# A change to a kernel

A Trainium2 kernel in Tile. Each change is traced through the code before it is run; then its result is given, and at the end why.

## The inputs

The reference program's inputs, by name, type and shape:

~~~text
x: float32 [2708, 512]
adj: float32 [2708, 2708]
L1_gnn_Wks: float32 [8, 512, 64]
L1_gnn_Wqs: float32 [8, 512, 64]
L1_gnn_Wvs: float32 [8, 512, 64]
L1_gnn_Wo: float32 [8, 64, 512]
L2_gnn_W1: float32 [512, 512]
L2_gnn_b1: float32 [512]
L2_gnn_W3: float32 [512, 512]
L2_gnn_b3: float32 [512]
L2_gnn_Wf: float32 [512, 512]
L2_gnn_bf: float32 [512]
L3_gnn_W: float32 [512, 512]
L3_gnn_b: float32 [512]
~~~

## The kernel

This version passes the check below. Parts that the changes do not touch are left out, as marked.

~~~python
from contextlib import ExitStack
from functools import partial
import concourse.bass as bass
import concourse.tile as tile
from concourse import mybir
from concourse.masks import make_identity
from concourse._compat import with_exitstack
FP = mybir.dt.float32
FR = mybir.dt.float32r
BF = mybir.dt.bfloat16
HF = mybir.dt.float16
U32 = mybir.dt.uint32
U8 = mybir.dt.uint8
I32 = mybir.dt.int32
AF = mybir.ActivationFunctionType
ALU = mybir.AluOpType
AX = mybir.AxisListType
PSUM = bass.MemoryType.PSUM
DRAM = bass.MemoryType.DRAM
P = 128
LN_EPS = 1e-5
NORM_EPS = 1e-12
MASK_SCALE = 1e16
SCORE_MAX = 1e8
SHIFT = 4096.0
UP = 1.0 + 2.0**-13
EPS12 = 2.0**-12
DENSE = 6
LEAD = 3
CHUNKS = (0, 10, 9, 8, 7, 7, 7, 7, 6, 6, 6, 6, 6, 6, 6, 5, 6, 5, 5, 5, 5, 2)
# ... lines 31 to 50 left out
):
    nc = tc.nc
    N, D = x.shape
    H, _, DK = wk_d.shape
    NT = (N + P - 1) // P
    NFULL = N // P
    TAIL = N - NFULL * P
    NCD = D // P
    BLK = 512
    NB = (N + BLK - 1) // BLK
    UNIT = 4
    assert N % UNIT == 0
    NCH = 8 * ((max(CHUNKS) + 7) // 8)
    NCA = max(CHUNKS)
    NCL = max(CHUNKS[LEAD:])
    def rows(t):
        return min(P, N - t * P)
    def dense_of(m):
        return 0 if m == NT - 1 else DENSE
    const = ctx.enter_context(tc.tile_pool(name="const", bufs=1))
    dram = ctx.enter_context(tc.tile_pool(name="dram", bufs=1, space=DRAM))
    ident = const.tile([P, P], FP, name="ident")
    make_identity(nc, ident)
    ones = const.tile([P, P], FP, name="ones")
    nc.gpsimd.memset(ones, 1.0)
    eps = const.tile([P, 1], FP, name="eps")
    nc.gpsimd.memset(eps, LN_EPS)
    x1 = [dram.tile([P, D], FP, name=f"x1_{t}") for t in range(NT)]
    x2 = [dram.tile([P, D], FP, name=f"x2_{t}") for t in range(NT)]
    hid = dram.tile([N + 1, D], FP, name="hid")
    hidr = dram.tile([N + 1 - DENSE * P, D], FP, name="hidr")
    y = dram.tile([N, D], FP, name="y")
    h0d = dram.tile([N + 1, D], FP, name="h0d")
    g1d = dram.tile([N + 1, D], FP, name="g1d")
    g2d = dram.tile([N + 1, D], FP, name="g2d")
    listed = [dram.tile([P, max(CHUNKS[m], 1), rows(m)], FP, name=f"lst_{m}") for m in range(NT)]
    nonzero = [
        dram.tile([P, dense_of(m) + CHUNKS[m], rows(m)], U8, name=f"nz_{m}") for m in range(NT)
    ]
    GROUP, QUAD = 3, P // 4
    NGROUP = (NT + GROUP - 1) // GROUP
    BEHIND = DENSE * P
    WIDE, LOW = (N - BEHIND) // 4, BEHIND // 2
    assert WIDE * 4 == N - BEHIND and WIDE < BLK and LOW * 2 == BEHIND
    cnt_b = dram.tile([NGROUP + 1, P, WIDE], BF, name="cnt_b")
    cnt_l = dram.tile([NGROUP + 1, P, LOW], BF, name="cnt_l")
    rank_b = dram.tile([NGROUP, P, WIDE], HF, name="rank_b")
    rank_l = dram.tile([1, N], HF, name="rank_l")
    idx = const.tile([P, NT], U32, name="idx")
    BAD_BOUND, BAD_NEG, BAD_MANY = NT, NT + 1, 2 * NT + 1
    bad = const.tile([P, 3 * NT + 1], FP, name="bad")
    nc.gpsimd.memset(bad, 0.0)
    flag = const.tile([P, 1], I32, name="flag")
    idx_g = const.tile([P, NT, NCH], U32, name="idx_g")
    rdeg = const.tile([P, NT], FP, name="rdeg")
    ones_b = const.tile([P, 1], BF, name="ones_b")
    nc.gpsimd.memset(ones_b, 1.0)
    adj_units = bass.AP(adj_t.tensor, 0, [[UNIT, N * N // UNIT], [1, UNIT]])
    def span(t):
        return slice(t * P, t * P + rows(t))
    def project(acc, hT, n, w):
        for c in range(NCD):
            nc.tensor.matmul(
                acc[:n], hT[:, c, :n], w[:, c, :], start=(c == 0), stop=(c == NCD - 1)
            )
    def load_w(pool, src, name, first=None):
        w = pool.tile([P, NCD, D], FP, name=name)
        if first:
            first(w)
        nc.sync.dma_start(out=w, in_=src.rearrange("(c p) k -> p c k", p=P))
        return w
    def norm(pool, xt, n, dst, func=AF.Identity):
        stats = pool.tile([P, nc.vector.BN_STATS_DIM], FP, name="stats")
        nc.vector.bn_stats(stats[:n], xt[:n])
        mv = pool.tile([P, nc.vector.BN_AGGR_DIM], FP, name="mv")
        nc.vector.bn_aggr(mv[:n], stats[:n])
        rstd = pool.tile([P, 1], FP, name="rstd")
        nc.scalar.activation(rstd[:n], mv[:n, 1:2], AF.Sqrt, bias=eps[:n])
        nc.vector.reciprocal(rstd[:n], rstd[:n])
        shift = pool.tile([P, 1], FP, name="shift")
        nc.vector.tensor_scalar(
            shift[:n], mv[:n, 0:1], rstd[:n], -1.0, op0=ALU.mult, op1=ALU.mult
        )
        nc.scalar.activation(dst[:n], xt[:n], func, scale=rstd[:n], bias=shift[:n])
    def transpose_relu(psum, hn, n, dst):
        pt = psum.tile([P, NCD, P], FP, name="pt")
        for c in range(NCD):
            nc.tensor.transpose(pt[:, c, :n], hn[:n, c * P : (c + 1) * P], ident[:n, :n])
        nc.scalar.activation(dst, pt[:, :, :n], AF.Relu)
    def split_b(hi, lo, s, v, scale=1.0):
        nc.scalar.activation(hi, v, AF.Copy, scale=UP * scale)
        if scale == 1.0:
            nc.vector.tensor_tensor(lo, v, hi.bitcast(FP), ALU.subtract)
        else:
            nc.vector.scalar_tensor_tensor(
                lo, v, scale, hi.bitcast(FP), op0=ALU.mult, op1=ALU.subtract
            )
        nc.vector.scalar_tensor_tensor(
            s, lo.bitcast(FP), SHIFT, hi.bitcast(FP), op0=ALU.mult, op1=ALU.add
        )
        nc.scalar.activation(lo, lo.bitcast(FP), AF.Copy, scale=-SHIFT)
    def split_w(pool, raw, tag):
        w = [pool.tile([P, NCD, D], FR, name=f"{tag}{i}") for i in range(3)]
        for c in range(NCD):
            split_b(*(part[:, c, :] for part in w), raw[:, c, :])
        return w
    short = ctx.enter_context(ExitStack())
    wset = short.enter_context(tc.tile_pool(name="wset", bufs=1))
    with tc.tile_pool(name="l0_slab", bufs=2) as slabs, tc.tile_pool(
        name="l0_h", bufs=1
    ) as hp, tc.tile_pool(name="l0_w", bufs=2) as wp, tc.tile_pool(
        name="l0_acc", bufs=2, space=PSUM
    ) as ps_acc, tc.tile_pool(name="l0_small", bufs=1, space=PSUM) as ps_small, tc.tile_pool(
        name="l0_list", bufs=3, space=PSUM
    ) as ps_list, tc.tile_pool(name="l0_tr", bufs=1, space=PSUM) as ps_tr, tc.tile_pool(
        name="l0_y", bufs=1, space=PSUM
    ) as ps_y:
        zero = wp.tile([1, D], FP, name="xt", bufs=3)
# ... lines 169 to 172 left out
        idx_a = hp.tile([P, NT, NCH], U32, name="idx_a")
        counts = hp.tile([P, GROUP, QUAD], BF, name="counts")
# ... lines 175 to 177 left out
        ahead_of = hp.tile([P, P], FP, name="ahead_of")
# ... lines 179 to 181 left out
        place_i = hp.tile([P, NCH], I32, name="place_i")
        nc.gpsimd.iota(place_i, pattern=[[P, NCH]], base=1, channel_multiplier=1)
        places = hp.tile([P, NCH], FP, name="places")
        nc.vector.tensor_copy(places, place_i)
        pending, pending_c = [], []
        def in_slab():
            return slabs.tile([P, N], FP, name="ar", bufs=3).bitcast(HF)
        def count(masks):
            ms = list(masks)
            r, g = len(ms), NGROUP if ms[0] == 0 else ms[0] // GROUP
            for num, w, first, dst in ((2, LOW, 0, cnt_l), (4, WIDE, BEHIND, cnt_b)):
                bank = ps_list.tile([P, BLK], FP, name="list")
# ... lines 194 to 205 left out
                t = hp.tile([P, w], BF, name=f"counts{num}")
# ... lines 207 to 211 left out
        def degrees():
# ... lines 213 to 215 left out
            deg = ps_list.tile([P, NT], FP, name="list")
# ... lines 217 to 226 left out
            if TAIL:
                nc.vector.reciprocal(rdeg[:TAIL, NFULL:], deg[:TAIL, NFULL:])
        def load_counts(g, r, dst):
            for num, w, first, src in ((2, LOW, 0, cnt_l), (4, WIDE, BEHIND, cnt_b)):
                nc.sync.dma_start(
                    out=dst[:, first : first + num * w].rearrange("i (b w) -> i b w", b=num),
                    in_=src[g, : num * QUAD].rearrange("(b i) w -> i b w", b=num)[:r],
                )
        def rank_blocks(ms, last_block):
            rk = hp.tile([P, WIDE], HF, name="rk")
            sums, offs = (wp.tile([P, 1], FP, name=name) for name in ("sums", "offs"))
            nc.vector.tensor_scalar(
                rk, last_block, 1.0, None, op0=ALU.min, op1=ALU.add, accum_out=sums
            )
            ahead = ps_list.tile([P, BLK], FP, name="list")
            nc.tensor.matmul(ahead[:, :1], ahead_of, sums, start=True, stop=True)
            nc.scalar.copy(offs, ahead[:, :1])
            nc.vector.tensor_tensor_scan(rk, rk, rk, offs[:, 0:1], ALU.add, ALU.max)
            nc.sync.dma_start(out=rank_b[ms[0] // GROUP], in_=rk)
# ... lines 246 to 265 left out
        def load_ranks(m):
            first = dense_of(m) * P
            num = N - first
            if first:
                ranks = slabs.tile([P, N + 1 - BEHIND], HF, name="ranks", bufs=2)
# ... lines 271 to 275 left out
                )
            else:
                ranks = in_slab()[:, : N + 1]
                nc.sync.dma_start(out=ranks[:, :N], in_=rank_l.to_broadcast([P, N]))
            ranks_of[m] = ranks
        def search(m):
# ... lines 282 to 284 left out
            end = wp.tile([P, 1], FP, name="end")
            nc.vector.tensor_scalar_add(end, ranks[:, num - 1 : num], 1.0)
            nc.vector.tensor_copy(ranks[:, num : num + 1], end)
            want = wp.tile([P, NCH], FP, name="want")
            nc.vector.tensor_scalar(want, places, end, None, op0=ALU.min)
            for c0 in range(0, CHUNKS[m], 8):
                c = slice(c0, c0 + 8)
                at = wp.tile([P, 8], U32, name="found")
# ... lines 293 to 301 left out
                node = wp.tile([P, 8], FP, name="node")
# ... lines 303 to 320 left out
        NGG = NT - DENSE
        h0 = {}
        def load_h0(ts):
            for t in ts:
                h0[t] = hp.tile([P, D], FP, name=f"h{t}")
                nc.sync.dma_start(out=h0[t][: rows(t)], in_=x[span(t)])
        def norm_h0(ts):
            for t in ts:
                n = rows(t)
                norm(wp, h0[t], n, h0[t], AF.Relu)
                nc.gpsimd.dma_start(out=h0d[span(t)], in_=h0[t][:n])
        def behind(dst, last):
            nc.vector.tensor_copy(dst, last)
        wv = wset.tile([P, NCD, D], FP, name="wa0")
        wo = wset.tile([P, NCD, D], FP, name="wa1")
        def load_values():
            for h in range(H):
                nc.sync.dma_start(
                    out=wv[:, :, h * DK : (h + 1) * DK],
                    in_=wv_d[h].rearrange("(c p) k -> p c k", p=P),
                )
            nc.sync.dma_start(out=wo, in_=wo_d.rearrange("(c p) k -> p c k", p=P))
        def value_weights():
            wvo = hp.tile([P, NCD, D], FP, name="wvo")
            wvt = wset.tile([P, NCD, D], FP, name="wa2")
            for r in range(NCD):
                pt = ps_tr.tile([P, NCD, P], FP, name="pt")
# ... lines 348 to 350 left out
            for r in range(NCD):
                acc = ps_y.tile([P, D], FP, name="yacc")
# ... lines 353 to 355 left out
        def score_bound(last):
            sq = hp.tile([P, 2], FP, name="sq")
            for i, src in enumerate((wq_d, wk_d)):
                wqk = wset.tile([P, NCD, D], FP, name=f"wa{i}")
                wqk = wqk.rearrange("p c k -> p (c k)")
                behind(wqk[:1, :1], last)
                nc.sync.dma_start(
                    out=wqk, in_=src.rearrange("h (a b) k -> (h a) (b k)", a=P // H)
                )
                nc.scalar.activation(wqk, wqk, AF.Square, accum_out=sq[:, i : i + 1])
            tot = ps_small.tile([P, P], FP, name="rb")
# ... lines 367 to 373 left out
        FIRST = list(range(LEAD, LEAD + GROUP))
        ZERO = list(range(LEAD))
        LATE = FIRST + ZERO
        masks, row, slab = {}, {}, {}
        def load_slab(m):
            n = rows(m)
            if m in slab:
                return
            slab[m] = slabs.tile([P, N], FP, name="ar", bufs=3)
            nc.sync.dma_start(out=slab[m][:n], in_=adj[m * P : m * P + n])
        def flag_negative(m, sum_sgn, cnt):
            n = rows(m)
            nc.vector.tensor_tensor(
                bad[:n, BAD_NEG + m : BAD_NEG + m + 1], sum_sgn[:n], cnt[:n], ALU.not_equal
            )
        def count_signs(m):
            sgn = slabs.tile([P, N], BF, name="sgn", bufs=GROUP)
            cnt, sum_sgn = (wp.tile([P, 1], FP, name=name, bufs=4) for name in ("cnt", "sum_sgn"))
            nc.scalar.activation(sgn, slab[m], AF.Sign, accum_out=sum_sgn)
            nc.scalar.activation(sgn, sgn, AF.Relu, accum_out=cnt)
            flag_negative(m, sum_sgn, cnt)
        def row_norm(m):
            n = rows(m)
            ar = slab[m]
            cnt, sum_sgn = (wp.tile([P, 1], FP, name=name, bufs=4) for name in ("cnt", "sum_sgn"))
            rn, deg = (wp.tile([P, 1], FP, name=name, bufs=10) for name in ("rn", "deg"))
            sgn = slabs.tile([P, N], BF, name="sgn", bufs=GROUP)
            nc.scalar.activation(sgn[:n], ar[:n], AF.Sign, accum_out=sum_sgn[:n])
            if m in LATE:
                cnt = sum_sgn
            else:
                nc.scalar.activation(sgn[:n], sgn[:n], AF.Relu, accum_out=cnt[:n])
            nc.scalar.activation(rn[:n], cnt[:n], AF.Sqrt)
            nc.vector.tensor_scalar_max(rn[:n], rn[:n], NORM_EPS)
            nc.vector.reciprocal(rn[:n], rn[:n])
            if m not in LATE:
                flag_negative(m, sum_sgn, cnt)
            masks[m], row[m] = sgn, (rn, deg, cnt)
        def row_sum(m):
            n = rows(m)
            ar = slab[m]
            rn, deg, cnt = row[m]
            rsum = wp.tile([P, 1], FP, name="rsum")
            nc.scalar.activation(ar[:n], ar[:n], AF.Copy, accum_out=rsum[:n])
            nc.vector.scalar_tensor_tensor(
                deg[:n], cnt[:n], rn[:n], rsum[:n], op0=ALU.mult, op1=ALU.add
            )
            nc.vector.reciprocal(deg[:n], deg[:n])
        def attended(m):
# ... lines 423 to 426 left out
            top = wp.tile([P, 8], FP, name="top")
            nc.vector.max(top[:n], ar[:n])
            at_top = wp.tile([P, 8], U32, name="at_top")
# ... lines 430 to 438 left out
        def gather_adj(m):
            n, num = rows(m), CHUNKS[m]
            for c0 in range(0, num, NCL):
                k = min(NCL, num - c0)
                ac = slabs.tile([P, NCL, P], FP, name="ac", bufs=3)
                for c in range(k):
                    nc.gpsimd.indirect_dma_start(
                        out=ac[:, c, :n],
                        out_offset=None,
                        in_=adj_units,
# ... lines 449 to 452 left out
                if m < LEAD:
                    nc.gpsimd.dma_start(out=listed[m][:, c0 : c0 + k], in_=ac[:, :k, :n])
            gathers[m] = ac[:, :k, :n]
        def gather_rows(m):
            gs = []
            for c in range(CHUNKS[m]):
                g = hp.tile([P, D], FP, name=f"h{DENSE + gather_slot[0] % NGG}")
# ... lines 460 to 478 left out
        def load_block(m, ts):
            n, k = rows(m), rows(ts[0])
            at = slabs.tile([P, PIECE0, P], FP, name="at", bufs=3)
            nc.sync.dma_start(
                out=at[:k, : len(ts), :n],
                in_=adj_t[
                    ts[0] * P : ts[0] * P + k * len(ts), m * P : m * P + n
                ].rearrange("(t p) m -> p t m", p=k),
            )
            return at, k
        def incidence(m):
            n = rows(m)
            rn = row[m][0]
            dg = wp.tile([P, P], FP, name="dg")
            nc.vector.tensor_scalar(dg[:n, :n], ident[:n, :n], rn[:n], None, op0=ALU.mult)
            rb = ps_small.tile([P, P], FP, name="rb")
            nc.tensor.matmul(rb[:, :n], ones[:n], dg[:n, :n], start=True, stop=True)
            def add_head(inc, a, k, num):
                nc.vector.scalar_tensor_tensor(
                    inc,
                    a,
                    0.0,
                    rb[:k, :n].unsqueeze(1).to_broadcast([k, num, n]),
                    op0=ALU.is_gt,
                    op1=ALU.mult,
                )
                nc.vector.tensor_tensor(inc, inc, a, ALU.add)
# ... lines 506 to 510 left out
            for ts in pieces:
                at, k = blocks.pop(m) if m in blocks else load_block(m, ts)
                d = (slice(0, k), slice(0, len(ts)), slice(0, n))
                inc = slabs.tile([P, PIECE0, P], FP, name="inc", bufs=3)
                add_head(inc[d], at[d], k, len(ts))
                pairs += [(inc[:k, i, :n], h0[t][:k]) for i, t in enumerate(ts)]
            if m >= LEAD:
                ac, gs = gathers.pop(m)
                pending.append(lambda: nc.sync.dma_start(out=listed[m], in_=ac))
                inc = slabs.tile([P, NCL, P], FP, name="incl")[:, : CHUNKS[m], :n]
# ... lines 521 to 531 left out
        def do_next(num=1):
            for job in todo[:num]:
                if job.func is search and job.args[0] not in ranks_of:
                    load_ranks(job.args[0])
                job()
                if job.func is search:
                    listable.add(job.args[0])
            del todo[:num]
            if todo and todo[0].func is search and todo[0].args[0] not in ranks_of:
                load_ranks(todo[0].args[0])
# ... lines 542 to 566 left out
        def gathers_to(m):
            while near[0] <= min(m + 1, NT - 1) and near[0] in listable:
                gather_adj(near[0])
                near[0] += 1
            while far[0] <= min(m, near[0] - 1):
                gather_rows(far[0])
                far[0] += 1
        def after(m, hn):
            n = rows(m)
            hT = wp.tile([P, NCD, P], FP, name="hT")
            transpose_relu(ps_tr, hn, n, hT[:, :, :n])
            yacc = ps_y.tile([P, D], FP, name="yacc")
            project(yacc, hT, n, wvo)
            yo = wp.tile([P, D], FP, name="yo")
            nc.scalar.copy(yo[:n], yacc[:n])
            pending.append(
                lambda: nc.sync.dma_start(out=y[m * P : m * P + n], in_=yo[:n])
            )
        def load_x(m):
            n = rows(m)
            xs[m] = wp.tile([P, D], FP, name="xt", bufs=3)
            nc.sync.dma_start(out=xs[m][:n], in_=x[m * P : m * P + n])
        def store(m, xt):
            n = rows(m)
            pending.append(lambda: nc.sync.dma_start(out=x1[m][:n], in_=xt[:n]))
        def flush_counts():
            for issue in pending_c:
                issue()
            pending_c.clear()
        def flush():
            flush_counts()
            for issue in pending:
                issue()
            pending.clear()
# ... lines 601 to 609 left out
        incs, hns, xs = {0: incidence(0)}, {}, {}
# ... lines 611 to 619 left out
        for m in range(NT):
# ... lines 621 to 628 left out
            acc = ps_acc.tile([P, D], FP, name="acc")
# ... lines 630 to 643 left out
            hns[m] = wp.tile([P, D], FP, name="hn")
# ... lines 645 to 673 left out
    gp = short.enter_context(tc.tile_pool(name="g", bufs=1))
    wsetb = short.enter_context(tc.tile_pool(name="wsetb", bufs=1))
    ap = short.enter_context(tc.tile_pool(name="ap", bufs=2))
    wp = short.enter_context(tc.tile_pool(name="wp", bufs=2))
    ps_a = short.enter_context(tc.tile_pool(name="ps_a", bufs=2, space=PSUM))
    ps_t = short.enter_context(tc.tile_pool(name="ps_t", bufs=2, space=PSUM))
    ps_p = short.enter_context(tc.tile_pool(name="ps_p", bufs=1, space=PSUM))
    NGG = 8
    NSLOT = NT - 2
# ... lines 683 to 686 left out
    x3_last = dram.tile([P, D], FP, name="x3_last")
    idx_h = gp.tile([P, NT, NCA], U32, name="idx_h")
    NMARK = DENSE + NCA
    gather_slot = [0]
    def gathered():
        name = f"gg{gather_slot[0] % NGG}"
        gather_slot[0] += 1
        return gp.tile([P, D], FP, name=name)
    def sum_banks(dst, main, mixed, n):
        nc.scalar.activation(dst[:n], main[:n], AF.Copy, scale=1.0 - EPS12)
        nc.vector.scalar_tensor_tensor(
            dst[:n], mixed[:n], EPS12, dst[:n], op0=ALU.mult, op1=ALU.add
        )
    def sum_banks_scaled(dst, main, mixed, n):
        nc.scalar.activation(dst[:n], main[:n], AF.Copy, scale=SHIFT - 1.0)
        nc.vector.tensor_tensor(dst[:n], mixed[:n], dst[:n], ALU.add)
    def relu_parts(v, n):
        pt = ps_t.tile([P, NCD, P], FP, name="pt")
        for c in range(NCD):
            nc.tensor.transpose(pt[:, c, :n], v[:n, c * P : (c + 1) * P], ident[:n, :n])
        hi, lo, s = (
            wp.tile([P, NCD, P], FR, name=f"v_{part}") for part in ("hi", "lo", "s")
# ... lines 709 to 718 left out
    def project3(parts, n, w, pool=None, names=("main", "mixed")):
        hi, lo, s = parts
        whi, wlo, ws = w
        main, mixed = ((pool or ps_p).tile([P, D], FP, name=name) for name in names)
        for acc, a, b, first, last in (
            (main, hi, whi, True, False),
            (main, lo, wlo, False, True),
            (mixed, s, ws, True, True),
        ):
            for c in range(NCD):
                nc.tensor.matmul(
                    acc[:n],
                    a[:, c, :n],
                    b[:, c, :],
                    start=first and c == 0,
                    stop=last and c == NCD - 1,
                )
        return main, mixed
    PIECE = 3
    dense = [list(range(t, min(t + PIECE, DENSE))) for t in range(0, DENSE, PIECE)]
    others = [list(range(t, min(t + PIECE, NFULL))) for t in range(DENSE, NFULL, PIECE)]
    if TAIL:
        others.append([NFULL])
    def load_piece(m, ts):
        n, k = rows(m), rows(ts[0])
        raw = ap.tile([P, PIECE, P], FP, name="raw", bufs=3)
        nc.sync.dma_start(
            out=raw[:k, : len(ts), :n],
            in_=adj_t[ts[0] * P : ts[0] * P + k * len(ts), m * P : m * P + n].rearrange(
                "(t p) m -> p t m", p=k
            ),
        )
        return raw[:k, : len(ts), :n], k
    def load_listed(m):
        ac = ap.tile([P, NCA, P], FP, name="ac")[:, : CHUNKS[m], : rows(m)]
        nc.sync.dma_start(out=ac, in_=listed[m])
        return ac
    def gather(m, gd, gs=None, index=idx_g):
        gs = gs or [gathered() for _ in range(CHUNKS[m])]
        for c in range(CHUNKS[m]):
            nc.gpsimd.indirect_dma_start(
                out=gs[c],
                out_offset=None,
                in_=gd[:, :],
                in_offset=bass.IndirectOffsetOnAxis(ap=index[:, m, c : c + 1], axis=0),
            )
        return gs
    def aggregate(m, parts, shifted, gd, marked):
        n = rows(m)
        whole, num = dense_of(m), CHUNKS[m]
        if marked:
            nz = ap.tile([P, NMARK, P], U8, name="nz", bufs=3)
            def mark(i, a):
                k, ts = a.shape[:2]
                nc.scalar.activation(nz[:k, i : i + ts, :n], a, AF.Sign)
        main = ps_a.tile([P, D], FP, name="agg") if dense_of(m) else None
        mixed = ps_a.tile([P, D], FP, name="aggs")
        chunks = []
        if num:
            ac = load_listed(m)
            chunks = [(ac[:, c, :], g) for c, g in enumerate(gather(m, gd))]
            if marked:
                mark(whole, ac)
        for ts in dense if dense_of(m) else []:
            gs = [parts(t) for t in ts]
            raw, k = load_piece(m, ts)
            hi, lo, s = (
                ap.tile([P, PIECE, P], FR, name=f"a_{part}") for part in ("hi", "lo", "s")
            )
            d = (slice(0, k), slice(0, len(ts)), slice(0, n))
            if marked:
                mark(ts[0], raw)
            nc.scalar.activation(hi[d], raw, AF.Copy, scale=UP)
            nc.vector.tensor_tensor(lo[d], raw, hi[d].bitcast(FP), ALU.subtract)
            nc.vector.scalar_tensor_tensor(
                s[d], lo[d].bitcast(FP), SHIFT, hi[d].bitcast(FP), op0=ALU.mult, op1=ALU.add
            )
            for i, t in enumerate(ts):
                ghi, glo, gs_ = gs[i]
                first, last = t == 0, t == DENSE - 1
                for acc, a, b, st, sp in (
                    (main, hi, ghi, first, False),
                    (main, lo, glo, False, last),
                    (mixed, s, gs_, first, False),
                ):
                    nc.tensor.matmul(acc[:n], a[:k, i, :n], b[:k], start=st, stop=sp)
        if chunks:
            for c, (a, g) in enumerate(chunks):
# ... lines 807 to 812 left out
                )
        else:
            for ts in others:
                gs = [shifted(t) for t in ts]
                raw, k = load_piece(m, ts)
                for i, t in enumerate(ts):
                    nc.tensor.matmul(
                        mixed[:n], raw[:, i, :], gs[i][:k], start=False, stop=(t == NT - 1)
                    )
        if marked:
            nc.sync.dma_start(out=nonzero[m], in_=nz[:, : whole + num, :n])
        return main, mixed
    def aggregated(m, parts, shifted, gd, bias, marked=False):
        n = rows(m)
        u = wp.tile([P, D], FP, name="u")
        main, mixed = aggregate(m, parts, shifted, gd, marked)
        if dense_of(m):
            sum_banks(u, main, mixed, n)
            nc.vector.tensor_add(u[:n], u[:n], bias[:n])
        else:
            nc.vector.scalar_tensor_tensor(
                u[:n], mixed[:n], EPS12, bias[:n], op0=ALU.mult, op1=ALU.add
            )
        return relu_parts(u, n)
    def g_parts(t):
        return [gp.tile([P, D], FR, name=f"g{part}{t}") for part in ("hi", "lo", "s")]
    def load_bias(src, name):
        row = wsetb.tile([P, D], FP, name=name)
        nc.sync.dma_start(out=row, in_=src.unsqueeze(0).to_broadcast([P, D]))
        return row
    bias1 = load_bias(b1_d, "bias0")
    bias3 = load_bias(b3_d, "bias1")
    xs, ys, g1, g1p = {}, {}, {}, {}
    AHEAD = 9
    def fetch(t):
        n = rows(t)
        xs[t] = gp.tile([P, D], FP, name=f"slot{t % AHEAD}")
        nc.sync.dma_start(out=xs[t][:n], in_=x1[t][:n])
        ys[t] = gp.tile([P, D], FP, name=f"slot{AHEAD + t % AHEAD}")
        nc.gpsimd.indirect_dma_start(
            out=ys[t][:n],
            out_offset=None,
            in_=y[:, :],
            in_offset=bass.IndirectOffsetOnAxis(ap=idx[:n, t : t + 1], axis=0),
        )
    def first_product(t):
        if t in g1:
            return g1[t]
        n = rows(t)
        xt, hn = xs[t], ys[t]
        nc.vector.tensor_add(xt[:n], xt[:n], hn[:n])
        nc.sync.dma_start(out=x2[t][:n], in_=xt[:n])
        norm(wp, xt, n, hn)
        if t + AHEAD < NT:
            fetch(t + AHEAD)
        banks = (ps_a, ("agg", "aggs")) if t % 2 else ()
        main, mixed = project3(relu_parts(hn, n), n, w1, *banks)
        go = wp.tile([P, D], FP, name="go")
        sum_banks_scaled(go, main, mixed, n)
        nc.sync.dma_start(out=g1d[span(t)], in_=go[:n])
        g1[t] = go
        return go
    def first_parts(t):
        if t not in g1p:
            go = first_product(t)
            g1p[t] = g_parts(t)
            split_b(*g1p[t], go, EPS12)
        return g1p[t]
    for t in range(min(AHEAD, NT)):
        fetch(t)
    w3 = split_w(wsetb, wr, "wb")
    wr = load_w(wset, wf_d, "wr")
    for m in order_m:
        n = rows(m)
        parts = aggregated(m, first_parts, first_product, g1d, bias1, marked=True)
        if m == 0:
            wf = split_w(wset, wr, "wa")
            wr = load_w(wset, w_d, "wr")
        main, mixed = project3(parts, n, w3)
        go = wp.tile([P, D], FP, name="go")
# ... lines 893 to 897 left out
    def second_product(t):
        if t not in g2:
            n = rows(t)
            g2[t] = gp.tile([P, D], FP, name=f"slot{t % NSLOT}")
            nc.sync.dma_start(out=g2[t][:n], in_=g2d[span(t)])
        return g2[t]
    def second_parts(t):
        if t not in g2p:
            go = second_product(t)
            g2p[t] = g_parts(t)
            split_b(*g2p[t], go, EPS12)
        return g2p[t]
    def split_h(hi, ht, n):
        nc.scalar.copy(hi[:n], ht[:n])
        lo = ht[:n].bitcast(FR)
        nc.vector.tensor_tensor(lo, ht[:n], hi[:n].bitcast(FP), ALU.subtract)
        return hi[:n], lo
    halves = {}
    def hidden(t):
        if t not in halves:
            n = rows(t)
            ht = gp.tile([P, D], FP, name=f"glo{t}")
            nc.sync.dma_start(out=ht[:n], in_=hid[span(t)])
            halves[t] = split_h(gp.tile([P, D], FR, name=f"ghi{t}"), ht, n)
        return halves[t]
    def room():
        quad = wset.tile([P, NCD, D], FP, name="wr")
        for c in range(NCD):
            yield quad[:, c, :]
        i = 0
        while True:
            for _ in range(NGG):
                yield gathered()
            quad = wsetb.tile([P, NCD, D], FP, name=f"wb{i % 3}")
            i += 1
            for c in range(NCD):
                yield quad[:, c, :]
    places_h, part_slot = room(), [0]
    def part_room():
        name = ("v_hi", "v_lo", "v_s")[part_slot[0] % 3]
        part_slot[0] += 1
        return wp.tile([P, NCD, P], FR, name=name).rearrange("p c k -> p (c k)")
    FULL = (0, 1)
    listed_h, marks, banks = {}, {}, {}
    def gather_h(m):
        whole, num = dense_of(m), CHUNKS[m]
        nz = marks[m] = ap.tile([P, NMARK, P], U8, name="nz", bufs=3)
        nc.sync.dma_start(out=nz[:, : whole + num, : rows(m)], in_=nonzero[m])
        gd, index = (hidr, idx_h) if whole else (hid, idx_g)
        listed_h[m] = gather(m, gd, [next(places_h) for _ in range(num)], index)
    def bank_h(m):
        if m not in banks:
            banks[m] = ps_a.tile([P, D], FP, name=("agg", "aggs")[len(opened) % 2])
            opened.append(m)
        return banks[m]
    opened, tallies = [], {}
    def add_h(m, a, b, total):
        i = tallies[m] = tallies.get(m, 0) + 1
        nc.tensor.matmul(
            bank_h(m)[: rows(m)], a, b, start=(i == 1), stop=(i == total)
        )
    def products_of(m):
        return 2 * (dense_of(m) + CHUNKS[m])
    def whole_h(m, t0=0, t1=DENSE):
        n = rows(m)
        t1 = min(t1, dense_of(m))
        for ts in (range(t, min(t + PIECE, t1)) for t in range(t0, t1, PIECE)):
            mask = ap.tile([P, PIECE, P], FR, name="a_hi" if t1 - t0 > 1 else "a_s")
            nc.vector.tensor_copy(
                mask[:, : len(ts), :n], marks[m][:, ts[0] : ts[-1] + 1, :n]
            )
            for i, t in enumerate(ts):
                for half in hidden(t):
                    add_h(m, mask[:, i, :n], half, products_of(m))
    def listed_products(m):
        n = rows(m)
        whole, num = dense_of(m), CHUNKS[m]
        mask = ap.tile([P, NCA, P], FR, name="ac")[:, :num, :n]
        nc.scalar.copy(mask, marks[m][:, whole : whole + num, :n])
        for c, g in enumerate(listed_h.pop(m)):
            for half in split_h(part_room(), g, P):
                add_h(m, mask[:, c, :], half, products_of(m))
    def finish_h(m):
        n = rows(m)
        if m == NFULL:
            xo = wp.tile([P, D], FP, name="go")
            nc.sync.dma_start(out=xo[:n], in_=x3_last[:n])
        else:
            xo = x3.pop(m)
        nc.vector.scalar_tensor_tensor(
            xo[:n], banks.pop(m)[:n], rdeg[:n, m : m + 1], xo[:n], op0=ALU.mult, op1=ALU.add
        )
        nc.sync.dma_start(out=out[m * P : m * P + n], in_=xo[:n])
    full_h = {}
    def load_full():
        for i, t0 in enumerate(range(DENSE, NT, NCD)):
            quad = wset.tile([P, NCD, D], FP, name=("wa0", "wa1", "wa2", "wr")[i])
            for t in range(t0, min(t0 + NCD, NT)):
                nc.sync.dma_start(out=quad[: rows(t), t - t0, :], in_=hid[span(t)])
                full_h[t] = quad[:, t - t0, :]
    def full_steps(m, name):
        n = rows(m)
        total = 2 * DENSE + sum(map(len, others))
        banks[m] = ps_p.tile([P, D], FP, name=name)
        for t0 in range(0, DENSE, PIECE):
            mask, k = load_piece(m, list(range(t0, t0 + PIECE)))
            high = ap.tile([P, PIECE, P], FR, name="a_lo")
# ... lines 1005 to 1018 left out
    FIRST = 2
    for m in order_2:
# ... lines 1021 to 1032 left out
        z = wp.tile([P, D], FP, name="u")
# ... lines 1034 to 1036 left out
        if m == NFULL:
            xt = wp.tile([P, D], FP, name="u")
        else:
            place = {order_2[-1]: "gs0", NSLOT: f"slot{order_2[-1]}"}.get(m, f"slot{m}")
            xt = x3[m] = gp.tile([P, D], FP, name=place)
# ... lines 1042 to 1047 left out
        go = wp.tile([P, D], FP, name="go")
# ... lines 1049 to 1054 left out
    def in_steps():
        for i, m in enumerate(FULL):
            yield from full_steps(m, ("main", "mixed")[i % 2])
    steps = in_steps()
    AHEAD = 3
# ... lines 1060 to 1063 left out
    for i, m in enumerate(order_3):
# ... lines 1065 to 1076 left out
        if i == 1:
            some = wp.tile([P, 1], FP, name="some", bufs=1)
            nc.vector.tensor_reduce(some, bad, AX.X, ALU.add)
            tot = ps_t.tile([P, 1], FP, name="pt")
# ... lines 1081 to 1087 left out
    x3 = [dram.tile([P, D], FP, name=f"x3_{t}") for t in range(NT)]
    with tc.If(general > 0):
        with tc.tile_pool(name="l0_g", bufs=2) as gp, tc.tile_pool(
            name="l0_gh", bufs=1
        ) as hp, tc.tile_pool(name="l0_gps", bufs=2, space=PSUM) as ps:
            hs = []
            for t in range(NT):
                n = rows(t)
                xt = gp.tile([P, D], FP, name="xt")
                nc.sync.dma_start(out=xt[:n], in_=x[t * P : t * P + n])
                h = hp.tile([P, D], FP, name=f"h{t}")
                norm(gp, xt, n, h, AF.Relu)
                hs.append(h)
            for m in range(NT):
                n = rows(m)
                cols = slice(m * P, m * P + n)
                ar = gp.tile([P, N], FP, name="ar")
                nc.sync.dma_start(out=ar[:n], in_=adj[cols])
                pos = gp.tile([P, N], FP, name="pos", bufs=1)
                nc.vector.tensor_scalar(pos[:n], ar[:n], 0.0, None, op0=ALU.is_gt)
                rsum, cnt, rn = (
                    gp.tile([P, 1], FP, name=name) for name in ("rsum", "cnt", "rn")
# ... lines 1110 to 1115 left out
                dg = gp.tile([P, P], FP, name="dg")
                nc.vector.tensor_scalar(dg[:n, :n], ident[:n, :n], rn[:n], None, op0=ALU.mult)
                rb = ps.tile([P, P], FP, name="rb")
# ... lines 1119 to 1123 left out
                acc = ps.tile([P, D], FP, name="acc")
                for t in range(NT):
                    k = rows(t)
                    at = gp.tile([P, P], FP, name="at", bufs=4)
                    nc.sync.dma_start(out=at[:k, :n], in_=adj_t[t * P : t * P + k, cols])
                    inc = gp.tile([P, P], FP, name="inc")
# ... lines 1130 to 1136 left out
                xt = gp.tile([P, D], FP, name="xt")
# ... lines 1138 to 1142 left out
        with tc.tile_pool(name="l1_qkv", bufs=1) as qkvp:
            qT = qkvp.tile([P, NCD, N], FP, name="qT")
            kT = qkvp.tile([P, NCD, N], FP, name="kT")
            v = qkvp.tile([P, NT, D], FP, name="v")
            wo = load_w(qkvp, wo_d, "wo")
            qk_scale = float(DK) ** -0.5
            with tc.tile_pool(name="l1_pw", bufs=1) as pwp, tc.tile_pool(
                name="l1_ph", bufs=2
            ) as php, tc.tile_pool(name="l1_px", bufs=3) as pxp, tc.tile_pool(
                name="l1_pps", bufs=2, space=PSUM
            ) as ps_tr, tc.tile_pool(name="l1_pacc", bufs=4, space=PSUM) as ps_acc:
                wq, wk, wv = (
                    pwp.tile([P, NCD, D], FP, name=name) for name in ("wq", "wk", "wv")
# ... lines 1156 to 1162 left out
                for b in range(NB):
                    c0 = b * BLK
                    nb = min(BLK, N - c0)
                    hT = php.tile([P, NCD, BLK], FP, name="hT")
                    tiles = range(c0 // P, (c0 + nb + P - 1) // P)
                    for t in tiles:
                        n = rows(t)
                        o = t * P - c0
                        xt = pxp.tile([P, D], FP, name="xt")
                        nc.sync.dma_start(out=xt[:n], in_=x1[t][:n])
                        hn = pxp.tile([P, D], FP, name="hn")
                        norm(pxp, xt, n, hn)
                        transpose_relu(ps_tr, hn, n, hT[:, :, o : o + n])
                    for dst, w, scale in ((kT, wk, None), (qT, wq, qk_scale)):
                        for oc in range(NCD):
                            acc = ps_acc.tile([P, BLK], FP, name="acc")
# ... lines 1179 to 1190 left out
                    for t in tiles:
                        n = rows(t)
                        acc = ps_acc.tile([P, D], FP, name="acc")
                        project(acc, hT[:, :, t * P - c0 : t * P - c0 + n], n, wv)
                        nc.any.tensor_copy(v[:n, t, :], acc[:n])
            with tc.tile_pool(name="l1_bias", bufs=2) as bp, tc.tile_pool(
                name="l1_p", bufs=2
            ) as pp, tc.tile_pool(name="l1_pT", bufs=3) as ptp, tc.tile_pool(
                name="l1_x", bufs=1
            ) as xp, tc.tile_pool(name="l1_st", bufs=4) as stp, tc.tile_pool(
                name="l1_s", bufs=2, space=PSUM
            ) as ps_s, tc.tile_pool(name="l1_t", bufs=2, space=PSUM) as ps_t, tc.tile_pool(
                name="l1_o", bufs=1, space=PSUM
            ) as ps_o, tc.tile_pool(name="l1_y", bufs=1, space=PSUM) as ps_y:
                SW = 2 * BLK
                for m in range(NT):
                    n = rows(m)
                    cols = slice(m * P, m * P + n)
                    bias = bp.tile([P, N], FP, name="bias")
# ... lines 1210 to 1214 left out
                    sums = stp.tile([P, H], FP, name="sums")
                    acc_o = ps_o.tile([P, D], FP, name="acc_o")
                    for h in range(H):
                        oc, r0 = divmod(h * DK, P)
                        p = pp.tile([P, N], FP, name="p")
                        for s0 in range(0, N, SW):
                            sw = min(SW, N - s0)
                            s = ps_s.tile([P, SW], FP, name="s")
# ... lines 1223 to 1234 left out
                        nmax = stp.tile([P, 1], FP, name="nmax")
# ... lines 1236 to 1240 left out
                        for t0 in range(0, NT, 4):
                            ts = range(t0, min(t0 + 4, NT))
                            pt = ps_t.tile([P, 4, P], FP, name="pt")
                            pT = ptp.tile([P, 4, P], FP, name="pT")
# ... lines 1245 to 1264 left out
                    rs = stp.tile([P, H], FP, name="rs")
                    nc.vector.reciprocal(rs[:n], sums[:n])
                    o = xp.tile([P, D], FP, name="o")
# ... lines 1268 to 1273 left out
                    po = ps_y.tile([P, NCD, P], FP, name="y")
# ... lines 1275 to 1278 left out
                    oT = xp.tile([P, NCD, P], FP, name="oT")
                    nc.scalar.copy(oT[:, :, :n], po[:, :, :n])
                    yp = ps_y.tile([P, D], FP, name="y")
                    project(yp, oT, n, wo)
                    yo = xp.tile([P, D], FP, name="yo", bufs=2)
                    nc.vector.tensor_copy(yo[:n], yp[:n])
                    nc.sync.dma_start(out=y[cols], in_=yo[:n])
        with ExitStack() as gen:
            atp = gen.enter_context(tc.tile_pool(name="at", bufs=2))
            wp = gen.enter_context(tc.tile_pool(name="wp", bufs=3))
            hp = gen.enter_context(tc.tile_pool(name="hp", bufs=2))
            cntp = gen.enter_context(tc.tile_pool(name="cntp", bufs=1))
            ps_a = gen.enter_context(tc.tile_pool(name="ps_a", bufs=1, space=PSUM))
            ps_p = gen.enter_context(tc.tile_pool(name="ps_p", bufs=2, space=PSUM))
            l2 = gen.enter_context(ExitStack())
            gp = l2.enter_context(tc.tile_pool(name="g", bufs=2))
            wts = l2.enter_context(tc.tile_pool(name="wts", bufs=1))
# ... lines 1296 to 1299 left out
            b1, b3 = (wts.tile([P, NCD], FP, name=name) for name in ("b1", "b3"))
            nc.sync.dma_start(out=b1, in_=b1_d.rearrange("(c p) -> p c", p=P))
            nc.sync.dma_start(out=b3, in_=b3_d.rearrange("(c p) -> p c", p=P))
            bf, bl = (wts.tile([P, D], FP, name=name) for name in ("bf", "bl"))
            nc.sync.dma_start(out=bf, in_=bf_d.unsqueeze(0).to_broadcast([P, D]))
            nc.sync.dma_start(out=bl, in_=b_d.unsqueeze(0).to_broadcast([P, D]))
            degp = cntp.tile([P, NT, NB], FP, name="degp")
            nc.gpsimd.memset(degp, 0.0)
            GRP = 3
# ... lines 1309 to 1311 left out
            def adj_blocks(c0, nb):
                for g in groups:
                    a = atp.tile([P, GRP, BLK], FP, name="a")
# ... lines 1315 to 1327 left out
            def node_tiles(c0, nb):
                return range(c0 // P, (c0 + nb + P - 1) // P)
            def norm_project(xt, n, wmat, dst, bias=None):
                hn = wp.tile([P, D], FP, name="hn")
                norm(wp, xt, n, hn)
                hT = hp.tile([P, NCD, P], FP, name="hTt")
                transpose_relu(ps_p, hn, n, hT[:, :, :n])
                acc = ps_p.tile([P, D], FP, name="pj")
                project(acc, hT, n, wmat)
                if bias is None:
                    nc.vector.tensor_copy(dst, acc[:n])
                else:
                    nc.vector.tensor_add(dst, acc[:n], bias[:n])
            def aggregate_relu(g, bias, c0, nb, block, count):
                accs = [ps_a.tile([P, BLK], FP, name=f"agg{c}") for c in range(NCD)]
                for t, k, a in adj_blocks(c0, nb):
                    if count:
                        nz = wp.tile([P, BLK], FP, name="nz", bufs=2)
# ... lines 1346 to 1362 left out
                hT = hp.tile([P, NCD, BLK], FP, name="hT")
# ... lines 1364 to 1368 left out
            g1 = gp.tile([P, NT, D], FP, name="g")
            for t in range(NT):
                n = rows(t)
                xt = wp.tile([P, D], FP, name="xt")
                nc.sync.dma_start(out=xt[:n], in_=x1[t][:n])
                yt = wp.tile([P, D], FP, name="z")
                nc.sync.dma_start(out=yt[:n], in_=y[t * P : t * P + n])
                xo = wp.tile([P, D], FP, name="xo", bufs=4)
# ... lines 1377 to 1379 left out
            g2 = gp.tile([P, NT, D], FP, name="g")
            for block in range(NB):
# ... lines 1382 to 1384 left out
                for t in node_tiles(c0, nb):
                    n = rows(t)
                    acc = ps_p.tile([P, D], FP, name="pj")
                    project(acc, hT[:, :, t * P - c0 : t * P - c0 + n], n, w3)
                    nc.vector.tensor_copy(g2[:n, t, :], acc[:n])
            for block in range(NB):
# ... lines 1391 to 1394 left out
                for t in node_tiles(c0, nb):
                    n = rows(t)
                    xt = wp.tile([P, D], FP, name="xt")
                    nc.sync.dma_start(out=xt[:n], in_=x2[t][:n])
                    acc = ps_p.tile([P, D], FP, name="pj")
                    project(acc, hT[:, :, t * P - c0 : t * P - c0 + n], n, wf)
                    z = wp.tile([P, D], FP, name="z")
                    nc.vector.tensor_add(z[:n], acc[:n], bf[:n])
                    nc.scalar.activation(z[:n], z[:n], AF.Tanh)
                    xo = wp.tile([P, D], FP, name="xo", bufs=4)
# ... lines 1405 to 1407 left out
                for t, xo in xs.items():
                    n = rows(t)
                    ht = wp.tile([P, D], FP, name="z")
# ... lines 1411 to 1413 left out
            halves = gen.enter_context(tc.tile_pool(name="halves", bufs=1))
            hi = halves.tile([P, NT, D], FR, name="hi")
            lo = halves.tile([P, NT, D], FR, name="lo")
            for t in range(NT):
                n = rows(t)
                ht = wp.tile([P, D], FP, name="z")
# ... lines 1420 to 1424 left out
            rdeg = cntp.tile([P, NT], FP, name="rdeg_g")
            nc.vector.tensor_reduce(rdeg, degp, AX.X, ALU.add)
            nc.vector.reciprocal(rdeg, rdeg)
            for block in range(NB):
# ... lines 1429 to 1431 left out
                accs = {t: ps_a.tile([P, D], FP, name=f"agg{t - nodes[0]}") for t in nodes}
                xs = {}
                for t in nodes:
                    xs[t] = wp.tile([P, D], FP, name="x3t", bufs=4)
                    nc.sync.dma_start(out=xs[t][: rows(t)], in_=x3[t][: rows(t)])
                for t, k, a in adj_blocks(c0, nb):
                    nz = wp.tile([P, BLK], FR, name="mask", bufs=2)
# ... lines 1439 to 1449 left out
                for m in nodes:
                    n = rows(m)
                    xo = wp.tile([P, D], FP, name="xo", bufs=4)
# ... lines 1453 to 1456 left out
_INS = [
# ... lines 1458 to 1461 left out
def kernel(**inputs):
# ... lines 1463 to 1473 left out
    for name in _INS:
        a = _np.ascontiguousarray(given[name])
        arrays[f"in_{name}_dram"] = a
        args.append(nc.dram_tensor(f"in_{name}_dram", a.shape, _mybir.dt.from_np(a.dtype), kind="ExternalInput").ap())
    shape, dtype = given["x"].shape, _np.dtype("float32")
    args.append(nc.dram_tensor("out_0_dram", shape, _mybir.dt.from_np(dtype), kind="ExternalOutput").ap())
# ... lines 1480 to 1484 left out
~~~

## The check

Each version is built for the chip and then run in the instruction-level simulator with its race detector on. The run must end, and the outputs must be finite and agree with the reference within bounds. A version can fail by a data race, a semaphore race, a deadlock, NaN or inf, wrong values, a read of memory that it has not written, or a refusal by the build. The simulator fills memory that was never written with NaN and refuses most reads of bytes that still belong to an earlier tile. Tile gives a tile its slot at its first write; tiles of one tag take their slots in the order in which the code first writes them, while other ready work may be reordered; a deadlock over slots is found when the kernel is built. The race detector takes semaphore waits and drains, with what follows from them, as order. Queue order serves between TensorE's matmuls and transposes, except in the row-tile case below; on another engine it does not order a compute instruction's write after an earlier compute instruction's read, whatever the distance. It also counts as data races, when nothing orders them, two engines on one PSUM bank and 32-partition quadrant, reads included; two matmuls from different row tiles of one tiling mode into one bank and quadrant; and two Pool instructions in which different Q7 cores both read or both write the same 16 partitions, the cores being counted from each operand's start partition. A wait on an engine's compute instruction covers its earlier compute instructions. Most reads of SBUF or PSUM bytes last written under another tensor's name are refused, padding included.

## Change 1, to the kernel above

~~~diff
--- before.py
+++ after.py
@@ -113,6 +113,8 @@
             nc.tensor.matmul(
                 acc[:n], hT[:, c, :n], w[:, c, :], start=(c == 0), stop=(c == NCD - 1)
             )
+    def behind(dst, last):
+        nc.vector.tensor_copy(dst, last)
     def load_w(pool, src, name, first=None):
         w = pool.tile([P, NCD, D], FP, name=name)
         if first:
@@ -329,8 +331,6 @@
                 n = rows(t)
                 norm(wp, h0[t], n, h0[t], AF.Relu)
                 nc.gpsimd.dma_start(out=h0d[span(t)], in_=h0[t][:n])
-        def behind(dst, last):
-            nc.vector.tensor_copy(dst, last)
         wv = wset.tile([P, NCD, D], FP, name="wa0")
         wo = wset.tile([P, NCD, D], FP, name="wa1")
         def load_values():
@@ -401,6 +401,7 @@
             nc.scalar.activation(sgn[:n], ar[:n], AF.Sign, accum_out=sum_sgn[:n])
             if m in LATE:
                 cnt = sum_sgn
+                nc.vector.tensor_scalar_max(cnt[:n], cnt[:n], 0.0)
             else:
                 nc.scalar.activation(sgn[:n], sgn[:n], AF.Relu, accum_out=cnt[:n])
             nc.scalar.activation(rn[:n], cnt[:n], AF.Sqrt)
@@ -739,9 +740,12 @@
     others = [list(range(t, min(t + PIECE, NFULL))) for t in range(DENSE, NFULL, PIECE)]
     if TAIL:
         others.append([NFULL])
+    not_before = []
     def load_piece(m, ts):
         n, k = rows(m), rows(ts[0])
         raw = ap.tile([P, PIECE, P], FP, name="raw", bufs=3)
+        for last in not_before:
+            behind(raw[:1, 0, :1], last[:1, :1])
         nc.sync.dma_start(
             out=raw[:k, : len(ts), :n],
             in_=adj_t[ts[0] * P : ts[0] * P + k * len(ts), m * P : m * P + n].rearrange(
@@ -751,6 +755,8 @@
         return raw[:k, : len(ts), :n], k
     def load_listed(m):
         ac = ap.tile([P, NCA, P], FP, name="ac")[:, : CHUNKS[m], : rows(m)]
+        for last in not_before:
+            behind(ac[:1, 0, :1], last[:1, :1])
         nc.sync.dma_start(out=ac, in_=listed[m])
         return ac
     def gather(m, gd, gs=None, index=idx_g):
@@ -844,11 +850,14 @@
     bias3 = load_bias(b3_d, "bias1")
     xs, ys, g1, g1p = {}, {}, {}, {}
     AHEAD = 9
+    SOON = 2
     def fetch(t):
         n = rows(t)
         xs[t] = gp.tile([P, D], FP, name=f"slot{t % AHEAD}")
+        ys[t] = gp.tile([P, D], FP, name=f"slot{AHEAD + t % AHEAD}")
+        if t >= SOON:
+            behind(xs[t][:1, :1], ys[t - SOON][:1, :1])
         nc.sync.dma_start(out=xs[t][:n], in_=x1[t][:n])
-        ys[t] = gp.tile([P, D], FP, name=f"slot{AHEAD + t % AHEAD}")
         nc.gpsimd.indirect_dma_start(
             out=ys[t][:n],
             out_offset=None,
@@ -881,11 +890,14 @@
     for t in range(min(AHEAD, NT)):
         fetch(t)
     w3 = split_w(wsetb, wr, "wb")
-    wr = load_w(wset, wf_d, "wr")
+    landed = wp.tile([P, 1], FP, name="landed", bufs=1)
+    behind(landed[:1], ys[0][:1, :1])
     for m in order_m:
         n = rows(m)
+        not_before[:] = [landed] if m < 2 else []
         parts = aggregated(m, first_parts, first_product, g1d, bias1, marked=True)
         if m == 0:
+            wr = load_w(wset, wf_d, "wr", lambda w: behind(w[:1, 0, :1], g1[NFULL][:1, :1]))
             wf = split_w(wset, wr, "wa")
             wr = load_w(wset, w_d, "wr")
         main, mixed = project3(parts, n, w3)
~~~

### Trace

**Step 1. The hunks.**
- `behind` moves from inside the first `with` to before `load_w`; the body is unchanged.
- `row_norm`, LATE branch: a VectorE clamp in place on `sum_sgn` ([P,1], tag `sum_sgn`, bufs 4).
- `load_piece`: for each entry of `not_before`, one element of `raw` (bufs 3) is written before its DMA.
- `load_listed`: the same on `ac` (bufs 2).
- `fetch`: `ys[t]` is requested earlier; for t >= 2, `xs[t][0,0]` is written from `ys[t-2][0,0]`.
- Main loop: new tile `landed` in `wp`, bufs 1; `not_before` is set for m < 2; the `wf_d` load moves into `if m == 0`, with a first write from `g1[NFULL]`.

**Step 2. Sizes and names.** `CHUNKS` has 22 entries. WIDE < 512 with N = 768 + 4·WIDE bounds N below 2816, and NT = 22 puts it above 2688; NFULL is 21 if there is a tail. Does moving `behind` break a name? A `with` opens no Python scope, so `score_bound` still finds it; its new definition precedes all uses. `last` in `load_piece` is local. Closed.

**Step 3. The clamp.** `nc.vector.tensor_scalar_max(cnt[:n], cnt[:n], 0.0)` reads what the Sign activation's `accum_out=sum_sgn[:n]` wrote over the same n rows. It is fp32 SBUF to SBUF, legal on VectorE. ScalarE's Sqrt now waits for VectorE, which waits for ScalarE's Sign; the chain runs forwards. Could it hide a negative from the flag? `count_signs` makes its own `cnt` and `sum_sgn`. For a non-negative row the sum of signs is already at least 0, so values stay the same. `row_sum` was already the later reader, so the tile's life does not grow. Closed.

**Step 4. `fetch`, first trips.** t = 0 and 1: no extra write. t = 2: `behind(xs[2][:1,:1], ys[0][:1,:1])`. `ys[0]` was written by the gather `out=ys[t][:n]`, row 0 included. The copy waits for that DMA, and the `x1` load into `xs[2]` waits for the copy and overwrites the element. Initial fetches end at t = 8, which reads `ys[6]`. All pairs are [1,1] at partition 0, fp32.

**Step 5. `fetch`, a middle and the last trip.** During m = 0 the order is t = 0..5 in the dense pieces, then `others`. At `first_product(4)`, `fetch(13)` reads `ys[11]`, tag slot 9 + 2 = 11. Has that tile been replaced? The next one in slot11 is `ys[20]`, requested in `first_product(11)`, later. Has it been normalised over? Only `first_product(11)` does that; the write after this read is tracked. `xs[13]` uses slot4, held by `xs[4]`, whose last readers are the `x2` store and `norm`, both before `fetch(13)` in code. The last trip is `fetch(21)` in `first_product(12)`, reading `ys[19]`, fetched in `first_product(10)`. Every key exists.

**Step 6. Can `fetch` form a cycle?** The copy for `xs[13]` waits on the gather of `ys[11]`, which waits for `ys[2]` to be released by the transposes of tile 2. Those precede it. It does not wait on `ys[13]`, whose slot is freed only by tile 4's transposes, later in code. With SOON = 2 the dependence ends seven tiles ahead of the consumer and on finished tiles behind. No cycle.

**Step 7. `landed`.** `behind(landed[:1], ys[0][:1, :1])` comes after the initial fetches and before `first_product(0)` turns `ys[0]` into its normalised form. Row 0 is written; the readers take `last[:1,:1]`, only row 0. Nothing else uses the tag, so the slot is never contested.

**Step 8. `load_piece` under m = 0.** `raw[:1, 0, :1]` is [1,1], and the DMA covers it because k and n are at least 1. Does the VectorE write meet the tight `go` tag (bufs 2)? In `others`, `gs` is built for three tiles, 6, 7 and 8, before their matmuls, so `go[8]`'s first write needs `go[6]`'s matmul, which needs `raw` of that piece. Were the new copy stuck behind `go[8]`'s work on VectorE, this would be a cycle. The copy depends only on `landed` and a `raw` slot: pieces (0–2), (3–5), (6–8) fill three slots, so it is ready, and other ready work may pass the blocked write.

Piece (9–11) needs piece (0–2) released, whose printed readers are earlier activations and vector operations. Piece (15–17) needs piece (6–8)'s matmuls, long before. `go[11]`, `go[14]`, `go[17]`, `go[20]` repeat the case: the copy has no edge from the blocked `go`. The last piece, tile 21, has one tile. Closed.

**Step 9. `load_listed`.** m = 0 has no chunks. m = 1 has 10: `ac[:1, 0, :1]` is inside `[:, :10, :128]`, and the DMA then writes the whole view. When `not_before` is emptied, later calls are as before. If m = 1 were last in `order_m` (left out), `landed` would still be valid, since `wp` stays open.

**Step 10. The `wf_d` load.** The tag `wr` keeps its order: `split_w(wsetb, wr, "wb")` reads the old tile before the loop, then `wf_d`, then `w_d`. `g1[NFULL]` must exist: `g1d` is complete only after an m without chunks, so m = 0 runs all of `others`, including `[NFULL]`; `g1[21]` is set inside `aggregated`. Is its `go` slot still its own? The slots hold `go[20]` and `go[21]`; the next `go` is requested after `project3`, later than this read. Row 0 is written, since the tail has at least one row. The copy's [1,1] element of `w` is then overwritten by the DMA. `wa` tiles are replaced after every printed `first_product`, as in the old order.

**Step 11. Space.** The growth is one [P,1] tile, 32 bytes padded. With D = 512 (inferred), printed tiles give: gp 38912 + 2048 (20 slots) + 36864 + 16384 + about 896 = 95104; wset 32768; wsetb 28672; ap 4608 + 10240 + 6144 + 9216 = 30208; wp 4096 + 4096 + 12288 + about 320 = 20800; const about 3008. The total is 210560, against about 208 KiB from the Trainium skill's "SBUF" page. About 2400 bytes remain before unseen tiles; 32 is little.

**Step 12. Engines and races.** Each new copy is VectorE, SBUF to SBUF, fp32, no PSUM operand. A copy has one SBUF input, so it cannot be the first instruction of the different-quadrant hang of the Trainium skill's "VectorE: DVE Perf Modes". The DMAs after the copies are ordered by waits on tracked overlaps.

**Step 13. Weighing.** No fault was met. The riskiest new access is the VectorE first write of `raw` between pieces that share two `go` slots; it is closed by `behind(raw[:1, 0, :1], last[:1, :1])` depending only on `landed` and a free slot. The remaining doubt is in unseen lines and the tight space. The forecast is that the version passes.

Verdict before the run: it passes the check (chance of passing: 88 in 100).

### Result

The version passed the check.

## Why change 1 passed

A near version deadlocked:

~~~text
DeadlockException: Deadlock detected!
Tile bias0_7494 (needed by I-7495, InstDMACopy from kernel.py::847) is waiting for a slot of tag 'bias0' (without tag= or offset=, a tile's tag is its name) of pool 'wsetb' (bufs=1); all of that tag's slots are held by bias0_4029.
Tile slot9_4130 (needed by I-4135, InstDMACopy from kernel.py::861) is waiting for a slot of tag 'slot9' (without tag= or offset=, a tile's tag is its name) of pool 'g' (bufs=1); all of that tag's slots are held by slot9_4034.
[cut]
~~~

From that version to this one:

~~~diff
--- before.py
+++ after.py
@@ -891,8 +891,9 @@
         fetch(t)
     w3 = split_w(wsetb, wr, "wb")
-    ys_first = ys[0]
+    landed = wp.tile([P, 1], FP, name="landed", bufs=1)
+    behind(landed[:1], ys[0][:1, :1])
     for m in order_m:
         n = rows(m)
-        not_before[:] = [ys_first] if m < 3 else []
+        not_before[:] = [landed] if m < 2 else []
         parts = aggregated(m, first_parts, first_product, g1d, bias1, marked=True)
         if m == 0:
~~~

The delicate point is how long `ys[0]` stays held. `fetch(9)`, called in `first_product(0)`, puts `ys[9]` on tag `slot{AHEAD + t % AHEAD}`, which is slot9 with bufs=1. Its first write needs every reader of `ys[0]` to be finished.

`behind(landed[:1], ys[0][:1, :1])` copies one element before the loop, into a `wp` tag that nothing else uses. Later waits in `load_piece` and `load_listed` read only `landed`, so `ys[0]` is freed after tile 0's own work.

In the near version `ys_first = ys[0]` stayed in `not_before` for m < 3, so `behind(raw[:1, 0, :1], last[:1, :1])` read `ys[0]` far past `fetch(9)`. With m = 0 first, piece 9–11 needs `first_product(9)`, hence `ys[9]`; `ys[9]` waits for the copies at m = 1 and 2; their `raw` slots come only after m = 0's piece 9–11 finishes. That is a cycle. The message says slot9_4130 waits while slot9_4034 holds the only slot: likely `ys[9]` and `ys[0]`. The bias0 line is likely a consequence.

The deciding rule, from the check's statement and the message: a tile takes its slot at its first write, and a slot is held until its tile's last access, write or read. Whether lowering m < 3 to m < 2 alone would help was not run; by the code, the read at m = 1 would still close the cycle.

On a chip. No chip run of this version is shown, and a pass in the simulator leaves that open.

The trace in hindsight. The forecast was right. Step 7 decided it: `landed` is filled before `first_product(0)` and has its own uncontested tag. It argued from row coverage and `landed`'s slot, and did not say that this frees `ys[0]` for `ys[9]`; step 6 ran the matching slot argument only for `ys[11]` and `ys[13]`. Step 13 instead ranked `raw` against the two `go` slots as the riskiest access.

The slot indices and the 210560-byte total recount correctly.

Steps 5 and 8 rest on m = 0 coming first in the left-out `order_m`; step 10 rests partly on the left-out weight loads, and step 11 on D = 512 and unseen tiles. The result settles that the build found room and no slot cycle.

To carry over. When a tile in a rotating one-slot tag is kept as a wait token for later DMAs, find the next tile of that tag and check that no token read comes after work needing it; copying one element into a tile with its own tag ends the hold.
